# A change to a kernel

A Trainium2 kernel in raw Bass. Each change is traced through the code before it is run; then its result is given, and at the end why.

## The inputs

The reference program's inputs, by name, type and shape:

~~~text
x: float32 [6250, 128]
src: int32 [100000]
dst: int32 [100000]
edge_attr_128: float32 [100000, 128]
edge_type_8: int32 [100000]
L0_gnn_W: float32 [128, 128]
L0_gnn_b: float32 [128]
L0_gnn_We: float32 [128, 128]
L0_gnn_be: float32 [128]
L1_gnn_q_w: float32 [128, 128]
L1_gnn_q_b: float32 [128]
L1_gnn_k_w: float32 [128, 128]
L1_gnn_v_w: float32 [128, 128]
L1_gnn_out_w: float32 [128, 128]
L1_gnn_out_b: float32 [128]
L1_gnn_g1: float32 [128]
L1_gnn_b1: float32 [128]
L1_gnn_lin1_w: float32 [512, 128]
L1_gnn_lin1_b: float32 [512]
L1_gnn_lin2_w: float32 [128, 512]
L1_gnn_lin2_b: float32 [128]
L1_gnn_g2: float32 [128]
L1_gnn_b2: float32 [128]
L2_gnn_W1: float32 [8, 128, 256]
L2_gnn_root1: float32 [128, 256]
L2_gnn_b1: float32 [256]
L2_gnn_W2: float32 [8, 256, 128]
L2_gnn_root2: float32 [256, 128]
L2_gnn_b2: float32 [128]
L3_gnn_Wq: float32 [128, 128]
L3_gnn_bq: float32 [128]
L3_gnn_Wk: float32 [128, 128]
L3_gnn_bk: float32 [128]
L3_gnn_Wv: float32 [128, 128]
L3_gnn_bv: float32 [128]
L3_gnn_Wskip: float32 [128, 128]
L3_gnn_bskip: float32 [128]
L3_gnn_Wgate: float32 [256, 128]
L3_gnn_Wfuse: float32 [128, 128]
~~~

## The kernel

This version passes the check below. Parts that the changes do not touch are left out, as marked.

~~~python
from contextlib import ExitStack
import concourse.bass as bass
from concourse import mybir
P = 128
D = 128
N = 6250
E = 100000
NW = 50
NP = NW * P
REST = N - (N // P) * P
LASTW = N // P
T = 832
TB = 7
TA = TB * P
EP, EC = 125, E // 125
RELS = 8
# ... lines 17 to 19 left out
HID = 256
# ... lines 21 to 29 left out
X = mybir.AxisListType.X
class Chain:
    def __init__(self, eng, sem):
        self.eng, self.sem, self.n = eng, sem, 0
    def step(self, ins):
        ins.then_inc(self.sem, 1)
        self.n = self.n + 1
        self.eng.wait_ge(self.sem, self.n)
# ... lines 38 to 50 left out
def windows_of(nc, g, engine, first, count=4, at=TA, top=NW - 1):
    _, values = nc.values_load_multi_w_load_instructions(
        g.rows[0:1, bass.ds(first + at, count)], engines=(engine,), min_val=0, max_val=top,
        skip_runtime_bounds_check_because="tile_tables clamps every entry to this range")
    return values
# ... lines 56 to 64 left out
class Stage:
# ... lines 66 to 71 left out
    def sb(self, name, shape, dt=F32):
        return self.ctx.enter_context(self.nc.sbuf_tensor(f"{self.name}_{name}", shape, dt))
    def ps(self, name, shape=(P, 512), dt=F32):
        return self.ctx.enter_context(self.nc.psum_tensor(f"{self.name}_{name}", list(shape), dt))
def survey(nc, g, sem, a):
# ... lines 77 to 79 left out
    with Stage(nc, "sv") as st:
# ... lines 81 to 84 left out
        digit, junk = st.sb("digit", [EP, EC], BF16), st.sb("junk", [EP, EC], BF16)
        below, edge = st.sb("below", [EP, NW + 1]), st.sb("edge", [EP, NW])
        junks = st.sb("junks", [EP, 2, EC], BF16)
        first = st.sb("first", [P, NW + 1])
        cnti = st.sb("cnti", [P, NW], I32)
        ntile, begin, end, base, tmp, final, size = (
            st.sb(k, [P, NW]) for k in ("ntile", "begin", "end", "base", "tmp", "final", "size"))
        pairs, ahead = st.sb("pairs", [NW, NW]), st.sb("ahead", [NW, NW])
        mine, sums, wide = st.sb("mine", [NW, 1]), st.sb("sums", [NW, 2]), st.sb("wide", [NW, 2, NW])
        each, past = st.sb("each", [P, TB, NW]), st.sb("past", [P, TB, NW])
        spare, order = st.sb("spare", [P, NW]), st.sb("order", [P, 1])
# ... lines 96 to 103 left out
        dv, fell, flagged, counted, counts_in, totalled = (
# ... lines 105 to 107 left out
        with nc.Block() as block:
# ... lines 109 to 159 left out
            def _(dve):
                c = Chain(dve, dv)
                nc.vector.memset(g.x[:, LASTW * D:], 0.0).then_inc(x_rest, 1)
# ... lines 163 to 192 left out
                nc.vector.tensor_reduce(falls[:, :], fall[:, :], X, ALU.add).then_inc(fell, 1)
# ... lines 194 to 212 left out
                c.step(nc.vector.tensor_tensor(pairs[:, :], ahead[:, :], ntile[0:NW, :], ALU.mult))
                nc.vector.tensor_reduce(sums[:, 0:1], pairs[:, :], X, ALU.add)
                c.step(nc.vector.tensor_reduce(sums[:, 1:2], ahead[:, :], X, ALU.add))
                nc.vector.tensor_scalar(wide[:, 0, :], g.ident[0:NW, 0:NW], sums[:, 0:1], None, ALU.mult)
                nc.vector.tensor_scalar(wide[:, 1, :], g.ident[0:NW, 0:NW], sums[:, 1:2], None, ALU.mult).then_inc(ranked, 1)
                dve.wait_ge(spread_out, 1)
                nc.vector.tensor_copy(begin[:, :], ps[:, 128:128 + NW])
                c.step(nc.vector.tensor_copy(tmp[:, :], ps[:, 128 + NW:128 + 2 * NW]))
# ... lines 221 to 226 stand in the diff
                                                      ALU.mult, ALU.add))
                c.step(nc.vector.tensor_scalar(tmp[:, :], g.iota[:, 0:NW], float(NW - 1), None, ALU.subtract))
                tiles = g.tile_f[:, :].unsqueeze(2).broadcast_to([P, TB, NW])
                c.step(nc.vector.tensor_tensor(each[:, :, :], begin[:, :].unsqueeze(1).broadcast_to([P, TB, NW]), tiles,
# ... lines 231 to 252 left out
def tables(nc, g, sem, a, early, scratch):
    W = 16
    GR = EC // W
    B8 = TB + 1
    K = NW // 5
# ... lines 258 to 264 left out
    with Stage(nc, "tb") as st:
# ... lines 266 to 271 left out
        less, var, rstd, shift = (st.sb(k, [P, NW]) for k in ("less", "var", "rstd", "shift"))
        nsrc, rstd2, shift2 = (st.sb(k, [P, NW]) for k in ("nsrc", "rstd2", "shift2"))
        junk = scratch[:, 0:4 * D].rearrange("p (b f) -> p b f", b=4)
        hn = scratch[:, 4 * D:24 * D].rearrange("p (b w f) -> p b w f", b=4, w=5)
        ps = st.ps("ps")
        pt = [st.ps("pt0"), st.ps("pt1")]
        (dv, built, counted, squared, evened, rooted, scaled, normed, asked, answered, scaled2, sent_a, sent_d,
         laid, turned, taken, keyed, kept, out) = (
            sem("tb_" + k) for k in ("dv", "built", "counted", "squared", "evened", "rooted", "scaled", "normed",
# ... lines 281 to 289 left out
        with nc.Block() as block:
            @block.sync
            def _(sp):
# ... lines 293 to 299 left out
                sp.dma_start(g.rows[:, :], g.rows_d).then_inc(out, 16)
                sp.wait_ge(out, 64)
                sp.wait_ge(keyed, 1)
                for b in range(TB):
                    n = min(P, T - b * P)
                    sp.dma_start(view(g.keys_d.tensor, P + b * P * P, [[P, n], [1, P]]), keys[0:n, b, :]).then_inc(kept, 16)
                    sp.dma_start(view(g.local_d.tensor, b * P * P, [[P, n], [1, P]]), local[0:n, b, :]).then_inc(kept, 16)
                sp.dma_start(view(g.keys_d.tensor, 0, [[P, 1], [1, P]]), pads[:, :]).then_inc(kept, 16)
# ... lines 308 to 332 left out
            def _(act):
# ... lines 334 to 342 left out
                for v in range(NW):
                    nc.scalar.activation(g.h[:, v * D:(v + 1) * D], g.x[:, v * D:(v + 1) * D], ACT.Relu,
                                         bias=shift[:, v:v + 1], scale=rstd[:, v:v + 1]).then_inc(normed, 1)
# ... lines 346 to 359 left out
                for k in BY_ACT:
                    if turn_of[k]:
                        act.wait_ge(hn_out[slot[k]], 16 * turn_of[k])
                    for v in range(5 * k, 5 * k + 5):
                        nc.scalar.activation(hn[:, slot[k], v % 5, :], g.x[:, v * D:(v + 1) * D], ACT.Relu,
                                             bias=shift2[:, v:v + 1], scale=rstd2[:, v:v + 1]).then_inc(sent_a, 1)
# ... lines 366 to 383 left out
            def _(dve):
# ... lines 385 to 393 left out
                for i in range(GR):
                    if i >= 2:
                        dve.wait_ge(counted, i - 1)
                    cols = slice(i * W, (i + 1) * W)
# ... lines 398 to 404 left out
                    if i == LAY:
                        dve.wait_ge(got[1], 16 * B8)
                        dl, keep = rawf[:, :, 1, :], ok[:, :, :]
# ... lines 408 to 471 left out
def sort_edges(nc, g, sem, src, dst, etype, attr):
    LO, HI = P, NW
    S = 4
    with Stage(nc, "so") as st:
# ... lines 476 to 480 left out
        count, total, base = (st.sb(k, [EP, P]) for k in ("count", "total", "base"))
        before = st.sb("before", [EP, EP])
# ... lines 483 to 487 left out
        sent = [[sem(f"so_sent{k}{s}") for s in range(S)] for k in range(2)]
        fetched = [sem(f"so_fetched{s}") for s in range(S)]
        kept = [sem(f"so_kept{s}") for s in range(S)]
        with nc.Block() as block:
# ... lines 492 to 512 left out
            def _(dve):
                with dve.If(dve.value_load(g.unsorted[0:1, 0:1], min_val=0, max_val=E) > 0):
# ... lines 515 to 521 left out
                    for turn in range(2):
# ... lines 523 to 532 left out
                        first = c.n
# ... lines 534 to 545 left out
                        first = c.n
# ... lines 547 to 569 left out
            def _(pool):
                with pool.If(pool.value_load(g.unsorted[0:1, 0:1], min_val=0, max_val=E) > 0):
                    nc.gpsimd.iota(pay[:, :, 3:4], [[1, EC], [0, 1]], base=0, channel_multiplier=EC).then_inc(staged, 1)
                    def stage(i, s):
                        nc.gpsimd.tensor_copy(idx_s[:, s:s + 1], posi[:, bass.ds(i * S + s, 1)]).then_inc(staged, 1)
                    for turn in range(2):
                        pool.wait_ge(numbered, turn + 1)
                        with pool.Fori(0, EC // S) as i:
                            for s in range(S):
                                stage(i, s)
                                nc.gpsimd.tensor_copy(pay_s[:, s, :], pay[:, bass.ds(i * S + s, 1), :]
                                                      .rearrange("p one k -> p (one k)")).then_inc(staged, 1)
                            pool.wait_ge(staged, 2 * turn * EC + 2 * S * (i + 1) + 1)
                            pool.nop(nofuse=True)
                            for s in range(S):
                                pool.indirect_dma_start(g.pass_d[turn],
                                                        bass.IndirectOffsetOnAxis(idx_s[:, s:s + 1], 0),
                                                        pay_s[:, s, :], None).then_inc(sent[turn][s], 16)
                            for s in range(S):
                                pool.wait_ge(sent[turn][s], 16 * (i + 1))
# ... lines 590 to 592 left out
                    with pool.Fori(0, EC // S) as i:
# ... lines 594 to 597 left out
                        for s in range(S):
                            pool.indirect_dma_start(frow[:, s, :], None, attr,
                                                    bass.IndirectOffsetOnAxis(idx_s[:, s:s + 1], 0)).then_inc(fetched[s], 16)
                        for s in range(S):
# ... lines 602 to 620 stand in the diff
    def x_of(self, v):
# ... lines 622 to 627 stand in the diff
            if self.biases[k] is not None:
                sp.dma_start(self.bias[:, k * D:(k + 1) * D], self.biases[k].partition_broadcast(P)).then_inc(self.ld, 16)
    def prepare(self, dve):
        nc = self.nc
        c = Chain(dve, self.dv)
        nc.vector.memset(self.eps[:, :], EPS)
        for k in range(3):
            if self.biases[k] is None:
                nc.vector.memset(self.bias[:, k * D:(k + 1) * D], 0.0)
        dve.wait_ge(self.ld, 16 * self.loads)
# ... lines 638 to 658 stand in the diff
        act.nop(nofuse=True)
        nc.scalar.activation(self.junk[:, :], self.x_of(v), ACT.Identity,
                             accum_out=self.total[:, :]).then_inc(self.squared, 1)
        act.wait_ge(self.squared, 3 * k + 1)
# ... lines 663 to 665 left out
        nc.scalar.activation(self.junk[:, :], self.x_of(v), ACT.Square, bias=self.less[:, :],
                             accum_out=self.var[:, :]).then_inc(self.squared, 1)
        act.wait_ge(self.squared, 3 * k + 3)
        nc.scalar.activation(self.rstd[:, :], self.var[:, :], ACT.Sqrt, bias=self.eps[:, :],
                             scale=1.0 / D).then_inc(self.rooted, 1)
    def scales(self, dve, k):
        nc = self.nc
        dve.wait_ge(self.rooted, k + 1)
# ... lines 674 to 699 stand in the diff
        if not first:
            pe.wait_ge(self.biased, k)
            pe.wait_ge(self.queried, k)
        self.nc.tensor.matmul(self.po[:, 0:3 * D], self.ht[:, :], self.w[:, :], start=True, stop=True) \
            .then_inc(self.projected, 1)
    def add_bias(self, dve, k, first=False):
        v = self.window(mybir.EngineType.DVE, k)
        dve.wait_ge(self.projected, k + 1)
        self.nc.vector.tensor_tensor(self.query_of(v), self.po[:, 2 * D:3 * D], self.bias[:, 2 * D:],
                                     ALU.add).then_inc(self.queried, 1)
        if not first:
            dve.wait_ge(self.stored, 16 * k)
        self.nc.vector.tensor_tensor(self.vk[:, :], self.po[:, 0:2 * D], self.bias[:, 0:2 * D],
                                     ALU.add).then_inc(self.biased, 1)
def gather_nodes(nc, g, sem, name, table, index, coef, weights, biases, scale, queries):
    R = 32
# ... lines 716 to 718 left out
    with Stage(nc, name) as st:
        rows = st.sb("rows", [P, R, D])
        sel = st.sb("sel", [P, V, G, P])
        ps = [st.ps(f"ps{b}") for b in range(B)]
        nodes = Nodes(nc, g, sem, st, name, weights, biases, False, scale, queries)
        gathered = [sem(f"{name}_g{r}") for r in range(R // G)]
        sel_made, summed, added = sem(name + "_sel"), sem(name + "_summed"), sem(name + "_added")
        with nc.Block() as block:
            @block.gpsimd
            def _(pool):
                for t in range(MOST):
                    n = t // G
                    if t >= R and t % G == 0:
                        pool.wait_ge(summed, t - R + G)
                    pool.indirect_dma_start(rows[:, t % R, :], None, table, bass.IndirectOffsetOnAxis(index[:, t:t + 1], 0)) \
                        .then_inc(gathered[n % (R // G)], 16)
            @block.sync
# ... lines 736 to 743 stand in the diff
                nodes.land(sp)
            @block.scalar
            def _(act):
                act.wait_ge(nodes.ready, 1)
# ... lines 748 to 754 stand in the diff
                pe.wait_ge(nodes.ready, 1)
                for t in range(T):
                    n, i, r = t // G, t // S, t % S
                    if t % G == 0:
# ... lines 759 to 773 left out
            def _(dve):
# ... lines 775 to 792 left out
                nodes.prepare(dve)
                make_sel(0)
                make_sel(1)
                for n in range(T // G):
                    i, q = n // (S // G), n % (S // G)
                    if n + 2 < T // G:
                        make_sel(n + 2)
                    for s in range(G):
                        add(n * G + s)
# ... lines 802 to 808 stand in the diff
                    nodes.scales(dve, k)
                    nodes.join(dve, k)
                    nodes.add_bias(dve, k)
def gather_first(nc, g, sem, a, queries, own):
    R = 16
    G = 4
    B = 4
    H = 8
# ... lines 817 to 820 left out
    DVE_, ACT_, SP_ = mybir.EngineType.DVE, mybir.EngineType.Activation, mybir.EngineType.SP
    with Stage(nc, "l0e") as st:
        rows = st.sb("rows", [P, R, 2 * D])
# ... lines 824 to 829 left out
        deg, both, part, more, has = (st.sb("deg", [P, 1]), st.sb("both", [P, 2]), st.sb("part", [P, 2]), st.sb("more", [P, 1]),
# ... lines 831 to 835 left out
        rstd, shift = st.sb("rstd", [P, 1]), st.sb("shift", [P, 1])
        junk, hc, ht = st.sb("junk", [P, D]), st.sb("hc", [P, D]), st.sb("ht", [P, D])
        vk, prod = st.sb("vk", [P, 2 * D]), st.sb("prod", [P, D])
# ... lines 839 to 851 left out
        def reach(eng, one, value):
            if not isinstance(value, int) or value > 0:
                eng.wait_ge(one, value)
        def cols(v, n=D):
            return bass.ds(v * n, n)
        with nc.Block() as block:
# ... lines 858 to 865 left out
            def _(sp):
                def keep_x(k):
                    if here(k):
                        v = window_of(nc, g, SP_, k)
                        sp.wait_ge(x_done, k + 1)
                        sp.dma_start(g.stash_d[:, cols(v)], g.x[:, cols(v)]).then_inc(x_kept, 16)
                def keep_turned(k):
                    if here(k):
                        v = window_of(nc, g, SP_, k)
                        sp.wait_ge(moved, k + 1)
                        sp.dma_start(g.stash_d[:, bass.ds(v * D + NP, D)], ht[:, :]).then_inc(ht_kept, 16)
                def store(k):
                    if here(k):
                        v = window_of(nc, g, SP_, k)
                        sp.wait_ge(halved, k + 1)
                        sp.dma_start(g.pair_d[bass.ds(v * P, P), :], vk[:, :]).then_inc(stored, 16)
                def steps(features):
                    def rows_of(i):
                        first = windows_of(nc, g, SP_, R * i, R, 0, E - P)
                        for r in range(R):
                            e0 = first[r]
                            reach(sp, summed, R * (i - 1) + r + 1)
                            sp.dma_start(rows[:, r, D:2 * D], features[bass.ds(e0, P), :]).then_inc(loaded[r], 16)
# ... lines 889 to 915 left out
            def _(act):
# ... lines 917 to 951 left out
                def norm(k):
                    v = window_of(nc, g, ACT_, k)
                    act.wait_ge(scaled, 2 * k + 2)
                    reach(act, turned, k)
                    act.nop(nofuse=True)
                    nc.scalar.activation(hc[:, :], g.x[:, cols(v)], ACT.Relu, bias=shift[:, :],
                                         scale=rstd[:, :]).then_inc(normed, 1)
# ... lines 959 to 1053 left out
            def _(dve):
                c = Chain(dve, dv)
                def add(t, s, w):
                    dve.wait_ge(summed, t + 1)
                    reach(dve, added, t)
                    one = acc[:, bass.ds(w * W0, W0)]
# ... lines 1060 to 1074 left out
                def count(k, v):
# ... lines 1076 to 1106 left out
                def leave(k, v):
# ... lines 1108 to 1111 left out
                    nc.vector.tensor_copy(vk[:, :], pv[:, 0:2 * D]).then_inc(halved, 1)
                    dve.wait_ge(queried, k + 1)
                    dve.wait_ge(halved, k + 1)
                    nc.vector.tensor_tensor(prod[:, :], q, vk[:, D:], ALU.mult).then_inc(multiplied, 1)
                    dve.wait_ge(multiplied, k + 1)
                    nc.vector.tensor_reduce(own[:, cols(v, H)], prod[:, :].rearrange("p (h d) -> p h d", h=H),
                                            X, ALU.add).then_inc(scored, 1)
# ... lines 1119 to 1166 left out
def after_first(nc, g, sem):
    W0 = 2 * D + RELS
    acc3 = g.acc0[:, :].rearrange("p (w f) -> p w f", f=W0)
    with Stage(nc, "l0b") as st:
        pc = st.ps("pc")
        dv, restored, lined = (sem("l0b_" + k) for k in ("dv", "restored", "lined"))
        with nc.Block() as block:
# ... lines 1174 to 1178 left out
            def _(dve):
# ... lines 1180 to 1184 left out
                c.step(nc.vector.tensor_copy(g.rel[:, late], g.late[:, 1, :]))
                nc.vector.tensor_copy(g.count[:, :].rearrange("p (w f) -> p w f", f=RELS), acc3[:, :, 2 * D:])
                nc.vector.scalar_tensor_tensor(g.msg_i[:, :], g.src_i[:, :], float(RELS), g.rel[:, :], ALU.mult, ALU.add)
                dve.wait_ge(lined, 1)
                nc.vector.tensor_scalar(g.lead[:, :], pc[:, 0:NS], g.tile_f[:, 0:1], None, ALU.is_equal)
                nc.vector.tensor_scalar(g.rest[:, :], pc[:, 0:NS], g.tile_f[:, 0:1], None, ALU.not_equal)
class Outputs:
# ... lines 1192 to 1215 stand in the diff
        sp.dma_start(self.wg[:, :], a["L3_gnn_Wgate"][0:P, :]).then_inc(sent, 16)
# ... lines 1217 to 1244 stand in the diff
        act.wait_ge(self.shared, k + 1)
        if k >= 1:
            act.wait_ge(self.mixed, k)
        for h in range(self.H):
            at = h * (D // self.H)
            act.nop(nofuse=True)
            ins = nc.scalar.activation(self.z[:, at:at + D // self.H], self.acc[:, self.part(v, at, D // self.H)],
# ... lines 1252 to 1255 left out
    def move(self, act, k):
        act.wait_ge(self.turned, k + 1)
        if k >= 1:
            act.wait_ge(self.gated, k)
        self.nc.scalar.copy(self.ht[:, :], self.po[:, 0:D]).then_inc(self.moved, 1)
    def shift(self, act, k):
        act.wait_ge(self.mixed, k + 1)
        self.nc.scalar.activation(self.xt[:, :], self.po[:, 0:D], ACT.Identity, bias=self.bs[:, 0:1]).then_inc(self.biased, 1)
    def squash(self, act, k):
        act.wait_ge(self.gated, k + 1)
        if k >= 1:
            act.wait_ge(self.weighed, k)
# ... lines 1268 to 1277 stand in the diff
        self.nc.tensor.matmul(self.po[:, 0:D], self.wskip[:, :], self.ht[:, :], start=True, stop=False)
        self.nc.tensor.matmul(self.po[:, 0:D], self.z[:, :], self.g.ident[:, :], start=False, stop=True).then_inc(self.mixed, 1)
    def gate(self, pe, k):
        pe.wait_ge(self.biased, k + 1)
        self.nc.tensor.matmul(self.po[:, 0:2 * D], self.xt[:, :], self.wf[:, :, :].rearrange("p k f -> p (k f)"),
                              start=True, stop=False)
        self.nc.tensor.matmul(self.po[:, 0:D], self.ht[:, :], self.wg[:, :], start=False, stop=True).then_inc(self.gated, 1)
    def prepare(self, dve):
        nc, g = self.nc, self.g
        at = 2 * TA
# ... lines 1288 to 1292 left out
    def cap(self, dve, k):
        v = self.window(mybir.EngineType.DVE, k)
        if k >= 1:
            dve.wait_ge(self.evened, k)
        self.nc.vector.tensor_scalar(self.den[:, :], self.acc[:, self.part(v, D, self.H)], 0.5, None,
                                     ALU.max).then_inc(self.capped, 1)
    def invert(self, dve, k):
        dve.wait_ge(self.capped, k + 1)
# ... lines 1301 to 1307 stand in the diff
        if k >= 1:
            dve.wait_ge(self.done, k)
        self.nc.vector.scalar_tensor_tensor(self.diff[:, 1, :], self.gates[:, 0, :], 1.0, self.diff[:, 0, :],
# ... lines 1311 to 1320 stand in the diff
    G = 4
    GS = S // G
    R = 48
    RG = R // G
    V = 4
    own = 2 * heads if first else heads
    late = outputs is not None
    LAG = 7
    TB3 = 512 // aw
    NB = 2 if late else 3
    with Stage(nc, name) as st:
        o = outputs(st) if late else None
        rows = g.xh[:, 0:R * 2 * D].rearrange("p (r f) -> p r f", f=2 * D)
# ... lines 1334 to 1342 left out
        both = st.sb("both", [P, 2 * P])
# ... lines 1344 to 1348 left out
        join = st.sb("join", [P, 2, P])
# ... lines 1350 to 1375 left out
        with nc.Block() as block:
# ... lines 1377 to 1385 left out
            def _(sp):
# ... lines 1387 to 1390 left out
                for s in range(NS):
# ... lines 1392 to 1396 left out
                    if s >= 2:
                        sp.wait_ge(fell, s - 1)
                        if first:
                            sp.wait_ge(firsts, s - 1)
                    sp.dma_start(mask[:, b, :, :].rearrange("p k e -> p (k e)"), g.mask_d[s * P:(s + 1) * P, :]) \
                        .then_inc(mask_in[b], 16)
                    sp.dma_start(ends[:, b, :, :], view(g.ends_d.tensor, s * S, [[0, HS], [TA, 2], [1, S]])) \
# ... lines 1404 to 1415 stand in the diff
                held = {}
                def look_up(n):
                    if n % GS == 0:
                        held["ws"] = windows_of(nc, g, mybir.EngineType.PE, n * G, S)
# ... lines 1420 to 1427 left out
                def turn_scores(b):
# ... lines 1429 to 1431 left out
                    nc.tensor.transpose(pb[:, 0:P], scores[:, b % 2, :], g.ident[:, :]).then_inc(scores_turned, 1)
# ... lines 1433 to 1590 left out
            def _(dve):
# ... lines 1592 to 1672 left out
                def shift(b):
# ... lines 1674 to 1822 left out
def layer1(nc, g, sem, a, queries, own):
    H = 8
    AW = D + 2 * H
    K = FF // P
# ... lines 1827 to 1849 left out
                norm = sd.sb("norm", [P, 2, 8])
# ... lines 1851 to 1867 left out
                def cols(k):
                    lo, hi = of_group(k)
                    return slice(lo * D, hi * D), (hi - lo) * D
# ... lines 1871 to 2098 left out
def gather_relations(nc, g, sem, name, table, index, width, acc, a):
    R = 16
    G = 4
    B = 5
    LAG = 3
    K3 = 3 * RELS
    with Stage(nc, name) as st:
        rows = st.sb("rows", [P, R, width])
# ... lines 2107 to 2114 left out
        pt, pm = st.ps("pt"), st.ps("pm")
        pr = pt[:, HID:HID + D]
        px = pt[:, HID + D:HID + 2 * D]
        w, root, bias = st.sb("w", [P, 2, RELS, D]), st.sb("root", [P, 2, D]), st.sb("bias", [P, D])
        hc, ht = st.sb("hc", [P, HID]), st.sb("ht", [P, 2, HID])
# ... lines 2120 to 2124 left out
        dv, split, selt_made, counted, marked, weighed, coef_made, sel_made, summed, added = (
            sem(f"{name}_{k}") for k in ("dv", "split", "selt", "counted", "marked", "weighed", "coef", "sel", "summed",
                                         "added"))
        ld, picked, turned, moved, rooted, mult, taken, biased, rtaken, own_out, own_turned, own_moved = (
            sem(f"{name}_{k}") for k in ("ld", "picked", "turned", "moved", "rooted", "mult", "taken", "biased", "rtaken",
                                         "own_out", "own_turned", "own_moved"))
        stored = [sem(f"{name}_stored{b}") for b in range(2)]
        with nc.Block() as block:
# ... lines 2133 to 2167 left out
            def _(act):
                for k in range(NW):
# ... lines 2170 to 2182 left out
                    for j in range(2):
                        nc.scalar.activation(ht[:, k % 2, j * P:(j + 1) * P], pt[:, j * P:(j + 1) * P], ACT.Relu,
                                             bias=b_own[:, j:j + 1]).then_inc(moved, 1)
# ... lines 2186 to 2191 left out
            def _(pe):
                def count(s, k0, k1):
# ... lines 2194 to 2348 left out
def layer2(nc, g, sem, a):
    with Stage(nc, "l2") as st:
        acc = st.sb("acc", [P, NW * HID])
        with Stage(nc, "l2a") as s1:
            W = 5
            K = NW // W
            x3 = g.x[:, :].rearrange("p (w f) -> p w f", f=D)
            w = s1.sb("w", [P, RELS, HID])
            ht = s1.sb("ht", [P, 2, D])
            msg = s1.sb("msg", [P, 2, RELS * HID])
            total, less = s1.sb("total", [P, NW]), s1.sb("less", [P, NW])
            var, rstd, shift = s1.sb("var", [P, NW]), s1.sb("rstd", [P, NW]), s1.sb("shift", [P, NW])
            junk = s1.sb("junk", [P, W, D])
            pt = [s1.ps("pt0"), s1.ps("pt1")]
# ... lines 2363 to 2366 left out
            stored = [sem(f"l2a_stored{b}") for b in range(2)]
            with nc.Block() as block:
# ... lines 2369 to 2381 left out
                def _(act):
# ... lines 2383 to 2392 left out
                    def norm(v):
                        act.wait_ge(scaled, v // W + 1)
                        nc.scalar.activation(g.h[:, v * D:(v + 1) * D], g.x[:, v * D:(v + 1) * D], ACT.Relu,
                                             bias=shift[:, v:v + 1], scale=rstd[:, v:v + 1]).then_inc(normed, 1)
# ... lines 2397 to 2424 left out
                def _(pe):
# ... lines 2426 to 2432 left out
                    for v in range(NW):
                        if v + 1 < NW:
                            turn(v + 1)
                        pe.wait_ge(moved, v + 1)
# ... lines 2437 to 2442 left out
                def _(dve):
# ... lines 2444 to 2452 left out
                    def scales(k):
# ... lines 2454 to 2456 left out
                        nc.vector.tensor_tensor(shift[:, ks], less[:, ks], rstd[:, ks], ALU.mult).then_inc(scaled, 1)
# ... lines 2458 to 2462 left out
                    for v in range(NW):
# ... lines 2464 to 2466 left out
                        if v >= 2:
                            dve.wait_ge(stored[v % 2], 16 * (v // 2))
# ... lines 2469 to 2477 left out
def layer3(nc, g, sem, a, out):
    H = 2
    AW = D + H
    with Stage(nc, "l3") as st:
        acc = st.sb("acc", [P, NW * AW])
        with Stage(nc, "l3t") as tables:
            queries = tables.sb("queries", [P, NP])
            gather_nodes(nc, g, sem, "l2f", g.msg2_d.rearrange("n (r f) -> (n r) f", r=RELS), g.msg_i, g.coef,
# ... lines 2486 to 2492 left out
def gnn_stack(nc, a, out):
    with ExitStack() as ctx:
        sem = Semaphores(nc)
        def sb(name, shape, dt=F32):
            return ctx.enter_context(nc.sbuf_tensor(name, shape, dt))
        g = Held()
        g.iota_i, g.tile_i = sb("iota_i", [P, P], I32), sb("tile_i", [P, TB], I32)
        g.iota, g.tile_f = sb("iota", [P, P]), sb("tile_f", [P, TB])
        g.ident, g.ones = sb("ident", [P, P]), sb("ones", [P, P])
# ... lines 2502 to 2504 left out
        g.dloc, g.rel, g.coef = sb("dloc", [P, TA]), sb("rel", [P, TA]), sb("coef", [P, TA])
        g.edges_d = nc.dram_tensor("edges_d", (3, E + P), I32, kind="Internal").ap()
        g.unsorted = sb("unsorted", [1, 1], I32)
        g.pass_d = [nc.dram_tensor(f"pass{k}_d", (E, 4), I32, kind="Internal").ap() for k in range(2)]
        g.attr_d = nc.dram_tensor("attr_d", (E, D), F32, kind="Internal").ap()
        g.rows = sb("rows", [1, 2 * TA + P], I32)
        g.deg = sb("deg", [P, NW])
        g.count = sb("count", [P, NW * RELS])
        g.rows_d = nc.dram_tensor("rows_d", (1, 2 * TA + P), I32, kind="Internal").ap()
        g.keys_d = nc.dram_tensor("keys_d", (P + T * P + P,), F32, kind="Internal").ap()
# ... lines 2515 to 2520 stand in the diff
        g.identb = sb("identb", [P, P], BF16)
        g.lead, g.rest = sb("lead", [P, NS]), sb("rest", [P, NS])
        g.by_head, g.of_head, g.by_tile = sb("by_head", [P, HS]), sb("of_head", [HS, P]), sb("by_tile", [P, S])
# ... lines 2524 to 2527 left out
        g.msg1_d = nc.dram_tensor("msg1_d", (NP, RELS * HID), F32, kind="Internal").ap()
# ... lines 2529 to 2534 left out
        first = middle.enter_context(Stage(nc, "l1t"))
# ... lines 2536 to 2569 left out
~~~

## The check

Each version is built for the chip and then run in the instruction-level simulator with its race detector on. The run must end, and the outputs must be finite and agree with the reference within bounds. A version can fail by a data race, a semaphore race, a deadlock, NaN or inf, wrong values, a read of memory that it has not written, or a refusal by the build. The simulator fills memory that was never written with NaN and refuses most reads of bytes that still belong to an earlier tile. The race detector takes semaphore waits and drains, with what follows from them, as order. Queue order serves between TensorE's matmuls and transposes, except in the row-tile case below; on another engine it does not order a compute instruction's write after an earlier compute instruction's read, whatever the distance. It also counts as data races, when nothing orders them, two engines on one PSUM bank and 32-partition quadrant, reads included; two matmuls from different row tiles of one tiling mode into one bank and quadrant; and two Pool instructions in which different Q7 cores both read or both write the same 16 partitions, the cores being counted from each operand's start partition. A wait on an engine's compute instruction covers its earlier compute instructions. Most reads of SBUF or PSUM bytes last written under another tensor's name are refused, padding included.

## Change 1, to the kernel above

~~~diff
--- before.py
+++ after.py
@@ -221,6 +221,11 @@
                 c.step(nc.vector.scalar_tensor_tensor(spare[:, :], tmp[:, :], g.tile_f[:, 0:1], g.iota[:, 0:NW],
                                                       ALU.is_equal, ALU.mult))
                 c.step(nc.vector.tensor_reduce(order[:, :], spare[:, :], X, ALU.add))
+                for k in range(2):
+                    nc.vector.tensor_scalar(spare[:, k:k + 1], g.tile_f[:, 0:1], float(NW + k),
+                                            tmp[:, LASTW - 1 + k:LASTW + k], ALU.is_equal, ALU.mult)
+                c.step(nc.vector.tensor_copy(spare[:, 2:3], order[:, :]))
+                c.step(nc.vector.tensor_reduce(order[:, :], spare[:, 0:3], X, ALU.add))
                 c.step(nc.vector.tensor_copy(g.orderi[:, :], order[:, :]))
                 c.step(nc.vector.tensor_tensor(end[:, :], begin[:, :], ntile[:, :], ALU.add))
                 c.step(nc.vector.scalar_tensor_tensor(base[:, :], begin[:, :], -128.0, first[:, 0:NW],
@@ -602,19 +607,20 @@
                             pool.wait_ge(kept[s], 16 * (i + 1))
                             pool.nop(nofuse=True)
 class Nodes:
+    EACH = 5
     def __init__(self, nc, g, sem, st, name, weights, biases, transposed, scale, queries):
         self.nc, self.g, self.queries, self.scale = nc, g, queries, scale
         self.weights, self.biases, self.transposed = weights, biases, transposed
         self.w, self.bias = st.sb("w", [P, 3 * D]), st.sb("bias", [P, 3 * D])
         self.total, self.less, self.var = st.sb("total", [P, 1]), st.sb("less", [P, 1]), st.sb("var", [P, 1])
         self.rstd, self.shift, self.eps = st.sb("rstd", [P, 1]), st.sb("shift", [P, 1]), st.sb("eps", [P, 1])
-        self.junk, self.hc, self.ht = st.sb("junk", [P, D]), st.sb("hc", [P, D]), st.sb("ht", [P, D])
-        self.vk, self.both = st.sb("vk", [P, 2 * D]), st.sb("both", [P, D])
+        self.junk, self.ht, self.vk = st.sb("junk", [P, D]), st.sb("ht", [P, D]), st.sb("vk", [P, 2 * D])
+        self.pairs = st.sb("pairs", [P, 2, self.EACH, 2, D])
         self.pt, self.po = st.ps("pt"), st.ps("po")
         (self.ld, self.ready, self.squared, self.rooted, self.scaled, self.normed, self.turned, self.moved, self.projected,
-         self.biased, self.queried, self.stored, self.h_kept, self.x_kept, self.joined, self.dv) = (
+         self.biased, self.queried, self.stored, self.kept, self.joined, self.dv) = (
             sem(f"{name}_{k}") for k in ("ld", "ready", "squared", "rooted", "scaled", "normed", "turned", "moved",
-                                         "projected", "biased", "queried", "stored", "h_kept", "x_kept", "joined", "ndv"))
+                                         "projected", "biased", "queried", "stored", "kept", "joined", "ndv"))
         self.loads = 3 + sum(b is not None for b in biases)
     def window(self, engine, k):
         return window_of(self.nc, self.g, engine, k)
@@ -622,6 +628,10 @@
         return self.g.x[:, bass.ds(v * D, D)]
     def query_of(self, v):
         return self.queries[:, bass.ds(v * D, D)]
+    def both_of(self, k):
+        return self.pairs[:, k // self.EACH % 2, k % self.EACH, 0, :]
+    def h_of(self, k):
+        return self.pairs[:, k // self.EACH % 2, k % self.EACH, 1, :]
     def load(self, sp):
         for k in range(3):
             sp.dma_start(self.w[:, k * D:(k + 1) * D], self.weights[k]).then_inc(self.ld, 16)
@@ -638,21 +648,18 @@
         c.step(nc.vector.tensor_scalar(self.w[:, 2 * D:], self.w[:, 2 * D:], self.scale, None, ALU.mult))
         nc.vector.tensor_scalar(self.bias[:, 2 * D:], self.bias[:, 2 * D:], self.scale, None,
                                 ALU.mult).then_inc(self.ready, 1)
-    def keep_x(self, sp, k):
-        v = self.window(mybir.EngineType.SP, k)
+    def keep(self, sp, k):
+        first = k - self.EACH + 1
         sp.wait_ge(self.joined, k + 1)
-        sp.dma_start(self.g.stash_d[:, bass.ds(v * D, D)], self.both[:, :]).then_inc(self.x_kept, 16)
-    def keep_h(self, sp, k):
-        v = self.window(mybir.EngineType.SP, k)
-        sp.wait_ge(self.normed, k + 1)
-        sp.dma_start(self.g.stash_d[:, bass.ds(v * D + NP, D)], self.hc[:, :]).then_inc(self.h_kept, 16)
+        sp.dma_start(self.g.late_d[:, first * 2 * D:(k + 1) * 2 * D],
+                     self.pairs[:, k // self.EACH % 2, :, :, :].rearrange("p w k f -> p (w k f)")).then_inc(self.kept, 16)
     def store(self, sp, k):
         v = self.window(mybir.EngineType.SP, k)
         sp.wait_ge(self.biased, k + 1)
         sp.dma_start(self.g.pair_d[bass.ds(v * P, P), :], self.vk[:, :]).then_inc(self.stored, 16)
     def land(self, sp):
-        for one in (self.x_kept, self.h_kept, self.stored):
-            sp.wait_ge(one, 16 * NW)
+        sp.wait_ge(self.kept, 16 * (NW // self.EACH))
+        sp.wait_ge(self.stored, 16 * NW)
     def stats(self, act, k):
         nc = self.nc
         v = self.window(mybir.EngineType.Activation, k)
@@ -674,26 +681,29 @@
         nc.vector.reciprocal(self.rstd[:, :], self.rstd[:, :]).then_inc(self.scaled, 1)
         dve.wait_ge(self.scaled, 2 * k + 1)
         nc.vector.tensor_tensor(self.shift[:, :], self.less[:, :], self.rstd[:, :], ALU.mult).then_inc(self.scaled, 1)
-    def join(self, dve, k, first=False):
+    def join(self, dve, k):
         v = self.window(mybir.EngineType.DVE, k)
         dve.wait_ge(self.normed, k + 1)
-        if not first:
-            dve.wait_ge(self.x_kept, 16 * k)
-        self.nc.vector.tensor_tensor(self.both[:, :], self.x_of(v), self.hc[:, :], ALU.add).then_inc(self.joined, 1)
-    def norm(self, act, k, first=False):
+        if k >= 2 * self.EACH:
+            dve.wait_ge(self.kept, 16 * (k // self.EACH - 1))
+        self.nc.vector.tensor_tensor(self.both_of(k), self.x_of(v), self.h_of(k), ALU.add).then_inc(self.joined, 1)
+    def norm(self, act, k):
         v = self.window(mybir.EngineType.Activation, k)
         act.wait_ge(self.scaled, 2 * k + 2)
-        if not first:
-            act.wait_ge(self.h_kept, 16 * k)
-            act.wait_ge(self.joined, k)
+        if k >= 2 * self.EACH:
+            act.wait_ge(self.kept, 16 * (k // self.EACH - 1))
         act.nop(nofuse=True)
-        self.nc.scalar.activation(self.hc[:, :], self.x_of(v), ACT.Relu, bias=self.shift[:, :],
+        self.nc.scalar.activation(self.h_of(k), self.x_of(v), ACT.Relu, bias=self.shift[:, :],
                                   scale=self.rstd[:, :]).then_inc(self.normed, 1)
     def turn(self, pe, k):
         pe.wait_ge(self.normed, k + 1)
-        self.nc.tensor.transpose(self.pt[:, 0:D], self.hc[:, :], self.g.ident[:, :]).then_inc(self.turned, 1)
+        if k >= 1:
+            pe.wait_ge(self.moved, k)
+        self.nc.tensor.transpose(self.pt[:, 0:D], self.h_of(k), self.g.ident[:, :]).then_inc(self.turned, 1)
     def move(self, act, k):
         act.wait_ge(self.turned, k + 1)
+        if k >= 1:
+            act.wait_ge(self.projected, k)
         self.nc.scalar.copy(self.ht[:, :], self.pt[:, 0:D]).then_inc(self.moved, 1)
     def project(self, pe, k, first=False):
         pe.wait_ge(self.moved, k + 1)
@@ -736,8 +746,8 @@
             def _(sp):
                 nodes.load(sp)
                 for k in range(NW):
-                    nodes.keep_h(sp, k)
-                    nodes.keep_x(sp, k)
+                    if k % nodes.EACH == nodes.EACH - 1:
+                        nodes.keep(sp, k)
                     if k >= 1:
                         nodes.store(sp, k - 1)
                 nodes.store(sp, NW - 1)
@@ -748,7 +758,7 @@
                 for k in range(NW):
                     act.wait_ge(added, min(S * (k + 3) + 12, T))
                     nodes.stats(act, k)
-                    nodes.norm(act, k, first=k == 0)
+                    nodes.norm(act, k)
                     nodes.move(act, k)
             @block.tensor
             def _(pe):
@@ -802,7 +812,7 @@
                     if q == 1 and i >= 4:
                         nodes.scales(dve, i - 4)
                     if q == 2 and i >= 4:
-                        nodes.join(dve, i - 4, first=i == 4)
+                        nodes.join(dve, i - 4)
                     if q == 3 and i >= 4:
                         nodes.add_bias(dve, i - 4, first=i == 4)
                 for k in range(NS - 4, NW):
@@ -1192,24 +1202,25 @@
     H = 2
     AW = D + H
     EACH = NW + 2
+    FEW = 3
+    LOADS = -(-NW // FEW) + 1
     def __init__(self, nc, g, sem, st, a, out, acc):
         self.nc, self.g, self.a, self.out, self.acc = nc, g, a, out, acc
         self.wskip, self.wg, self.wf = st.sb("wskip", [P, D]), st.sb("wg", [P, D]), st.sb("wf", [P, 2, D])
         self.bs, self.den = st.sb("bs", [P, 1]), st.sb("den", [P, self.H])
-        self.both, self.h = st.sb("o_both", [P, 2, D]), st.sb("o_h", [P, 2, D])
+        self.pairs = [t[:, 0:self.FEW * 2 * D].rearrange("p (w k f) -> p w k f", k=2, f=D) for t in (g.coef, g.rel)]
         self.z, self.ht, self.xt = st.sb("o_z", [P, D]), st.sb("o_ht", [P, D]), st.sb("o_xt", [P, D])
         self.gates, self.diff = st.sb("o_gates", [P, 2, D]), st.sb("o_diff", [P, 2, D])
         self.res = st.sb("o_res", [P, 2, D])
         self.po = st.ps("o_po")
         (self.ld, self.halved, self.clamped, self.capped, self.shared, self.evened, self.turned, self.moved, self.mixed,
-         self.biased, self.gated, self.acted, self.apart, self.weighed, self.done, self.sent) = (
+         self.biased, self.gated, self.acted, self.apart, self.weighed, self.done) = (
             sem(f"l3o_{k}") for k in ("ld", "halved", "clamped", "capped", "shared", "evened", "turned", "moved", "mixed",
-                                      "biased", "gated", "acted", "apart", "weighed", "done", "sent"))
+                                      "biased", "gated", "acted", "apart", "weighed", "done"))
         self.landed = [sem(f"l3o_landed{b}") for b in range(2)]
+        self.sent = [sem(f"l3o_sent{b}") for b in range(2)]
     def window(self, engine, k):
         return window_of(self.nc, self.g, engine, k) if k < NW else LASTW - 1 + k - NW
-    def cols(self, v, at=0):
-        return bass.ds(v * D + at, D) if not isinstance(v, int) else slice(v * D + at, v * D + at + D)
     def load(self, sp):
         a, sent = self.a, self.ld
         sp.dma_start(self.wskip[:, :], a["L3_gnn_Wskip"]).then_inc(sent, 16)
@@ -1217,28 +1228,52 @@
         sp.dma_start(self.wf[:, 0, :], a["L3_gnn_Wgate"][P:2 * P, :]).then_inc(sent, 16)
         sp.dma_start(self.wf[:, 1, :], a["L3_gnn_Wfuse"]).then_inc(sent, 16)
         sp.dma_start(self.bs[:, :], a["L3_gnn_bskip"].rearrange("(p o) -> p o", o=1)).then_inc(sent, 16)
-    def fetch(self, sp, k):
-        v = self.window(mybir.EngineType.SP, k)
-        if k >= 2:
-            sp.wait_ge(self.done, k - 1)
-        sp.dma_start(self.h[:, k % 2, :], self.g.stash_d[:, self.cols(v, NP)]).then_inc(self.landed[k % 2], 16)
-        sp.dma_start(self.both[:, k % 2, :], self.g.stash_d[:, self.cols(v)]).then_inc(self.landed[k % 2], 16)
+    def place(self, k):
+        return (k // self.FEW, k % self.FEW) if k < NW else (self.LOADS - 1, k - NW)
+    def both_of(self, k):
+        j, i = self.place(k)
+        return self.pairs[j % 2][:, i, 0, :]
+    def h_of(self, k):
+        j, i = self.place(k)
+        return self.pairs[j % 2][:, i, 1, :]
+    def wait_landed(self, eng, k):
+        j = self.place(k)[0]
+        eng.wait_ge(self.landed[j % 2], 16 * (j // 2 + 1 + (j == self.LOADS - 1)))
+    def fetch(self, sp, j):
+        if j >= 2:
+            sp.wait_ge(self.done, self.FEW * (j - 1))
+        if j < self.LOADS - 1:
+            first, n = j * self.FEW, min(self.FEW, NW - j * self.FEW)
+            sp.dma_start(self.pairs[j % 2][:, 0:n, :, :].rearrange("p w k f -> p (w k f)"),
+                         self.g.late_d[:, first * 2 * D:(first + n) * 2 * D]).then_inc(self.landed[j % 2], 16)
+            return
+        for i in range(2):
+            at = self.window_rank(sp, i)
+            sp.dma_start(self.pairs[j % 2][:, i, :, :].rearrange("p k f -> p (k f)"),
+                         self.g.late_d[:, bass.ds(at * 2 * D, 2 * D)]).then_inc(self.landed[j % 2], 16)
+    def window_rank(self, sp, i):
+        return windows_of(self.nc, self.g, mybir.EngineType.SP, NW + i, count=1, at=2 * TA)[0]
+    def fetch_after(self, sp, k):
+        if (k + 1) % self.FEW == 0 and (k + 1) // self.FEW + 1 < self.LOADS:
+            self.fetch(sp, (k + 1) // self.FEW + 1)
     def store(self, sp, k):
         if k == 0:
             sp.wait_ge(self.clamped, 1)
         if k < NW:
             v = windows_of(self.nc, self.g, mybir.EngineType.SP, k + P // 2, count=1, at=2 * TA, top=LASTW - 1)[0]
             sp.wait_ge(self.done, k + 1)
-            sp.dma_start(self.out[bass.ds(v * P, P), :], self.res[:, k % 2, :]).then_inc(self.sent, 16)
+            sp.dma_start(self.out[bass.ds(v * P, P), :], self.res[:, k % 2, :]).then_inc(self.sent[k % 2], 16)
             return
         if k == NW:
-            sp.wait_ge(self.sent, 16 * NW)
+            for one in self.sent:
+                sp.wait_ge(one, 16 * (NW // 2))
         v = LASTW - 1 + k - NW
         rows = min(P, N - v * P)
         sp.wait_ge(self.done, k + 1)
-        sp.dma_start(self.out[v * P:v * P + rows, :], self.res[0:rows, k % 2, :]).then_inc(self.sent, 16)
+        sp.dma_start(self.out[v * P:v * P + rows, :], self.res[0:rows, k % 2, :]).then_inc(self.sent[k % 2], 16)
     def land(self, sp):
-        sp.wait_ge(self.sent, 16 * self.EACH)
+        for one in self.sent:
+            sp.wait_ge(one, 16 * (self.EACH // 2))
     def share(self, act, k):
         nc = self.nc
         v = self.window(mybir.EngineType.Activation, k)
@@ -1268,10 +1303,10 @@
         self.nc.scalar.activation(self.gates[:, :, :].rearrange("p k f -> p (k f)"), self.po[:, 0:2 * D],
                                   ACT.Tanh).then_inc(self.acted, 1)
     def turn(self, pe, k):
-        pe.wait_ge(self.landed[k % 2], 32 * (k // 2 + 1))
+        self.wait_landed(pe, k)
         if k >= 1:
             pe.wait_ge(self.acted, k)
-        self.nc.tensor.transpose(self.po[:, 0:D], self.h[:, k % 2, :], self.g.ident[:, :]).then_inc(self.turned, 1)
+        self.nc.tensor.transpose(self.po[:, 0:D], self.h_of(k), self.g.ident[:, :]).then_inc(self.turned, 1)
     def mix(self, pe, k):
         pe.wait_ge(self.moved, k + 1)
         pe.wait_ge(self.evened, k + 1)
@@ -1301,7 +1336,7 @@
         self.nc.vector.reciprocal(self.den[:, :], self.den[:, :]).then_inc(self.shared, 1)
     def take_apart(self, dve, k):
         dve.wait_ge(self.acted, k + 1)
-        self.nc.vector.tensor_tensor(self.diff[:, 0, :], self.gates[:, 1, :], self.h[:, k % 2, :],
+        self.nc.vector.tensor_tensor(self.diff[:, 0, :], self.gates[:, 1, :], self.h_of(k),
                                      ALU.subtract).then_inc(self.apart, 1)
     def weigh(self, dve, k):
         dve.wait_ge(self.apart, k + 1)
@@ -1311,10 +1346,10 @@
                                             ALU.add, ALU.mult).then_inc(self.weighed, 1)
     def finish(self, dve, k):
         dve.wait_ge(self.weighed, k + 1)
-        dve.wait_ge(self.landed[k % 2], 32 * (k // 2 + 1))
+        self.wait_landed(dve, k)
         if k >= 2:
-            dve.wait_ge(self.sent, 16 * (k - 1))
-        self.nc.vector.scalar_tensor_tensor(self.res[:, k % 2, :], self.diff[:, 1, :], 0.5, self.both[:, k % 2, :],
+            dve.wait_ge(self.sent[k % 2], 16 * (k // 2))
+        self.nc.vector.scalar_tensor_tensor(self.res[:, k % 2, :], self.diff[:, 1, :], 0.5, self.both_of(k),
                                             ALU.mult, ALU.add).then_inc(self.done, 1)
 def attention_edges(nc, g, sem, name, heads, queries, first, acc, aw, outputs=None):
     HD = D // heads
@@ -1404,12 +1439,11 @@
                         .then_inc(mask_in[b], 16)
                     if late and s >= LAG + 2:
                         o.store(sp, s - LAG - 2)
-                        o.fetch(sp, s - LAG)
+                        o.fetch_after(sp, s - LAG - 2)
                 if late:
                     for k in range(NS - LAG - 2, o.EACH):
                         o.store(sp, k)
-                        if k + 2 < o.EACH:
-                            o.fetch(sp, k + 2)
+                        o.fetch_after(sp, k)
                     o.land(sp)
             @block.tensor
             def _(pe):
@@ -2515,6 +2549,7 @@
         g.node_d = nc.dram_tensor("node_d", (NP, D), F32, kind="Internal").ap()
         g.pair_d = nc.dram_tensor("pair_d", (NP, 2 * D), F32, kind="Internal").ap()
         g.stash_d = nc.dram_tensor("stash_d", (P, 2 * NP), F32, kind="Internal").ap()
+        g.late_d = nc.dram_tensor("late_d", (P, NW * 2 * D), F32, kind="Internal").ap()
         g.local_d = nc.dram_tensor("local_d", (T * P,), BF16, kind="Internal").ap()
         g.mask_d = nc.dram_tensor("mask_d", (T * HS, 4 * P), BF16, kind="Internal").ap()
         g.ends_d = nc.dram_tensor("ends_d", (2, TA), F32, kind="Internal").ap()
~~~

### Trace

1. Hunks, in order.
- survey: two `tensor_scalar` writes into `spare[:, 0:2]`, a copy into `spare[:, 2:3]`, a second reduce into `order`.
- Nodes init: `hc` and `both` go, `pairs` [P,2,5,2,D] comes, and `kept` replaces `h_kept` and `x_kept`.
- `both_of`, `h_of`: slot k//5%2, place k%5.
- `keep` and `land`: one DMA per five windows into `late_d`.
- `join`, `norm`, `turn`, `move`: new operands and waits on `kept`, `moved`, `projected`.
- gather_nodes: call sites.
- Outputs init: `pairs` are views of `g.coef` and `g.rel`; `sent` becomes two semaphores; `cols` goes.
- `place`, `wait_landed`, `fetch`, `fetch_after`, `store`, `land`: batches of three.
- `turn`, `take_apart`, `finish`: new operands and counts.
- attention_edges sync loop: `fetch_after`. gnn_stack: `late_d` (P, 12800).

2. survey. LASTW is 6250//128 = 48, so the columns of `tmp` are 47 and 48, both below 50. `tmp` still holds the ranks here, since `tmp[:, :], g.iota[:, 0:NW], float(NW - 1)` comes later. The preceding line selects window w where `tmp` equals `tile_f`, so order[p] is the window of rank p, and 0 for p of 50 and above. The new sum puts rank(47) at p = 50 and rank(48) at p = 51.
Does a write to `spare` meet the earlier reduce? That reduce is a `c.step`, waited. The two unchained writes touch distinct columns, and the wait after the copy covers them before the reduce reads `spare[:, 0:3]`. Rewriting `order` follows the copy that read it, also waited. The operands are one fp32 immediate and one [P,1] pointer scalar on VectorE, all in SBUF from partition 0. Closed.

3. Entries 50 and 51 at `2 * TA` lie inside the `2 * TA + P` columns of `g.rows`. The path from `orderi` to `rows_d` is left out. The lines of `Outputs.prepare` are left out too, but the store reads its result from entry 64 onward. The highest rank is 49, equal to the default `top`.

4. Slots of `pairs` in Nodes. Trips: k=0 uses slot 0 place 0, k=4 slot 0 place 4, k=5 slot 1 place 0, k=10 slot 0 again, k=49 slot 1 place 4. `keep` runs at k=4, 9, ..., 49: ten DMAs, and `land` asks 160. At k=10 `norm` and `join` wait for `kept` 16*(2-1) = 16, which is batch 0; at k=49 they wait for 16*8 = 128, batches 0 to 7, where slot 1 last held batch 7. Correct counts.

5. Can different increments meet `kept` >= 16? `keep(4)` and `keep(9)` share one semaphore. SP issues keep(4), store(3), store(4) and onward; keep(9) waits `joined` 10. join(9) follows add_bias(8) on DVE, which waits `stored` 128, hence store(7), issued after keep(4). The Trainium skill's DMA page says each participating engine's semaphore write is strongly ordered and lands only after every earlier write of that SDMA engine, across queues. Both transfers have 128 rows or partitions outermost, so both use all 16 engines. A full count from store(7) therefore puts keep(4)'s increments in place before keep(9) is issued. The `stored` waits go up one DMA at a time, since add_bias(k) waits 16*k before the next store can be released. This closes through `dve.wait_ge(self.stored, 16 * k)`, provided the detector credits that order; that is a residual risk.

6. Removed waits of `norm`. It dropped `joined` k, which protected `hc`. Now h_of(k) differs from h_of(k-1). For k=10, the earlier readers of slot 0 place 0 are the transpose (move(0) waited `turned`), join(0) (keep(4) waited `joined` 5) and the DMA (`kept`). Closed. `rstd` rewritten by stats(k+1): norm(k) is covered by move(k)'s wait on `turned`, which follows `normed`. `shift` rewritten by DVE waits `rooted` k+2, later still.

7. `pt` and `ht`. turn(k) waits `moved` k, so the PE write and the ACT read of the bank are ordered. move(k) waits `projected` k before overwriting `ht`. Could the new waits form a cycle? move(k) needs project(k-1), which needs `moved` k (move k-1), `biased` k-1 and `queried` k-1, all from older windows. PE's interleaving is left out; project(k-1) before turn(k) is the order the single `ht` implies. SP: keep(4) waits join(4), which precedes add_bias(4); add_bias(4) needs store(3), behind keep(4). join(4) itself follows add_bias(3), which needs store(2), issued at k=3. No cycle.

8. Layout. A keep writes 5*2*128 = 1280 columns as (w k f), both first and h second, by rank. A fetch reads (w k f) with k=2 by rank. They match. All 12800 columns are written and `land` finishes before attention starts.

9. Outputs batches. LOADS = 17+1 = 18. Each view takes 768 of 896 fp32 columns. Batch 16 has min(3, 50-48) = 2 windows. Batch 17 holds ranks of windows 47 and 48 by two DMAs; the highest start is 49*256, ending at 12800. `place(50)` gives (17,0) and `place(51)` gives (17,1).
The starting calls are left out; the old loop began at fetch 2, so 0 and 1 are issued there, and now they name batches 0 and 1. fetch_after(2) issues batch 2, fetch_after(47) issues 17, and fetch_after(50) computes 18 and skips.

10. `landed`. j=0 waits 16. j=16 waits 144, nine DMAs on semaphore 0. j=17 waits 16*(8+1+1) = 160: eight batches plus two DMAs. A second load to the same semaphore waits `done` 3*(j-1): for j=2 that is 3, for j=17 it is 48, so every reader of the old batch has passed its own wait. `done` follows the transpose through `acted` and `apart`, so overwriting the slot is safe.
Is a batch asked too late? Batch j is issued after store(3j-4), whereas old fetch(3j) came after store(3j-2). It is earlier, so no new deadlock.

11. `sent`. finish(2) waits 16 on semaphore 0, store(0). finish(51) waits 400 on semaphore 1, stores 1 to 49. The wait at k=NW asks 400 on each, and `land` asks 416 for 26 stores each. At most one store per semaphore is outstanding. Closed.

12. Are `g.coef` and `g.rel` free? `gather_nodes` takes `g.coef` as its coefficient in an earlier block, and `g.rel` feeds `msg_i` in `after_first`. The remaining lines of the late attention are left out; no printed one reads either. The views keep those tensors' own names. The removed `cols`, `both` and `h` have no remaining printed use in Outputs.

13. Space: `pairs` adds 10240 bytes and 1024 go, a net 9 KiB per partition in gather_nodes; the total cannot be formed. Outputs shrinks.

14. Weighing: every printed count and slot agrees. The riskiest access is norm(10) writing slot 0 while keep(4) may read it, closed by `act.wait_ge(self.kept, 16 * (k // self.EACH - 1))`; the shared `kept` semaphore is the main doubt, then hidden uses of `g.coef` or `g.rel`. A pass is expected.

Verdict before the run: it passes the check (chance of passing: 77 in 100).

### Result

The version passed the check. It also gave the right result on a Trainium2 chip.

## Why change 1 passed

A near version failed with a semaphore race:

~~~text
SemaphoreRace: DVE (I-122937) waits for semaphore $115 l3o_sent >= 688, which can be met by SP (I-93559) (incremented it to 688) and also by SP (I-93570) (incremented it to 704): on hardware the wait may pass after either.
~~~

From that version to this one:

~~~diff
--- before.py
+++ after.py
@@ -1215,8 +1215,9 @@
         self.po = st.ps("o_po")
         (self.ld, self.halved, self.clamped, self.capped, self.shared, self.evened, self.turned, self.moved, self.mixed,
-         self.biased, self.gated, self.acted, self.apart, self.weighed, self.done, self.sent) = (
+         self.biased, self.gated, self.acted, self.apart, self.weighed, self.done) = (
             sem(f"l3o_{k}") for k in ("ld", "halved", "clamped", "capped", "shared", "evened", "turned", "moved", "mixed",
-                                      "biased", "gated", "acted", "apart", "weighed", "done", "sent"))
+                                      "biased", "gated", "acted", "apart", "weighed", "done"))
         self.landed = [sem(f"l3o_landed{b}") for b in range(2)]
+        self.sent = [sem(f"l3o_sent{b}") for b in range(2)]
     def window(self, engine, k):
         return window_of(self.nc, self.g, engine, k) if k < NW else LASTW - 1 + k - NW
@@ -1262,14 +1263,16 @@
             v = windows_of(self.nc, self.g, mybir.EngineType.SP, k + P // 2, count=1, at=2 * TA, top=LASTW - 1)[0]
             sp.wait_ge(self.done, k + 1)
-            sp.dma_start(self.out[bass.ds(v * P, P), :], self.res[:, k % 2, :]).then_inc(self.sent, 16)
+            sp.dma_start(self.out[bass.ds(v * P, P), :], self.res[:, k % 2, :]).then_inc(self.sent[k % 2], 16)
             return
         if k == NW:
-            sp.wait_ge(self.sent, 16 * NW)
+            for one in self.sent:
+                sp.wait_ge(one, 16 * (NW // 2))
         v = LASTW - 1 + k - NW
         rows = min(P, N - v * P)
         sp.wait_ge(self.done, k + 1)
-        sp.dma_start(self.out[v * P:v * P + rows, :], self.res[0:rows, k % 2, :]).then_inc(self.sent, 16)
+        sp.dma_start(self.out[v * P:v * P + rows, :], self.res[0:rows, k % 2, :]).then_inc(self.sent[k % 2], 16)
     def land(self, sp):
-        sp.wait_ge(self.sent, 16 * self.EACH)
+        for one in self.sent:
+            sp.wait_ge(one, 16 * (self.EACH // 2))
     def share(self, act, k):
         nc = self.nc
@@ -1346,5 +1349,5 @@
         self.wait_landed(dve, k)
         if k >= 2:
-            dve.wait_ge(self.sent, 16 * (k - 1))
+            dve.wait_ge(self.sent[k % 2], 16 * (k // 2))
         self.nc.vector.scalar_tensor_tensor(self.res[:, k % 2, :], self.diff[:, 1, :], 0.5, self.both_of(k),
                                             ALU.mult, ALU.add).then_inc(self.done, 1)
~~~

The easiest place to break was the reuse of `res[:, k % 2, :]` in `finish`. `finish(k)` must know that `store(k-2)` has landed, while `store(k-1)` needs only `done` k and may already be in flight.

In the near version every store incremented one `sent`, and DVE waited `16 * (k - 1)`. The value 688 is 16*43, so the wait is that of k=44. `store(42)` is the 43rd increment, and `store(43)` raises the count to 704. Both can be in flight with their increments unordered, so either can meet the wait, as the message says. The Trainium skill's DMA page gives the rule: one semaphore per in-flight slot, because a later DMA's early engine increments can fill an earlier one's count.

Here `dve.wait_ge(self.sent[k % 2], 16 * (k // 2))` asks 352 on semaphore 0 at k=44, the 22 even stores 0 to 42. The next increment there is `store(44)`, which waits `done` 45 and so follows that very wait.

The original kernel had the same single `sent`. Likely `landed` protected it: `fetch(44)` was issued between `store(42)` and `store(43)`, and `finish(44)` waited for it first. Batch 14, which now holds window 44, is issued after `store(38)` and gives no such order.

The trace in hindsight. The forecast was right. Step 11 decided it: 16 at `finish(2)`, 400 at `finish(51)`, 416 per semaphore in `land`, and at most one store outstanding on each.

Step 11 did not say that moving the loads removed the order which the old single `sent` likely relied on. Step 14 ranked `kept` as the main doubt; the near version failed on `sent`.

The simulator pass settles for the detector the shared `kept` of step 5 and the reuse of `g.coef` and `g.rel` in step 12. The build settles the space of step 13. Steps 3, 7, 9 and 12 leaned on left-out lines: the `rows_d` path, PE's interleaving, the starting fetches and the remaining attention code.

To carry over. When loads are batched and issued at other points of a queue, recheck every wait on a semaphore that successive stores share: a count naming an older store is safe only if the newer store's increment is ordered after that wait or after the older store's increment, if another wait already shows that the older store has landed, or if each buffer slot has its own semaphore.
